# A change to a kernel

A Trainium2 kernel in raw Bass. Each change is traced through the code before it is run; then its result is given, and at the end why.

## The inputs

From the reference program:

~~~python
kernel_name = 'mk_lm_tower_d1_tok_ids768_r4_bb73b2'
~~~

The reference program's inputs, by name, type and shape:

~~~text
x: int32 [64, 128]
L0_tok_emb: float32 [50257, 192]
L0_attn_W_qkv: float32 [192, 4608]
L0_attn_b_qkv: float32 [4608]
L0_attn_W_proj: float32 [1536, 192]
L0_attn_b_proj: float32 [192]
L0_ffn_switch_w: float32 [192, 8]
L0_ffn_switch_b: float32 [8]
L0_ffn_w1: float32 [8, 192, 768]
L0_ffn_b1: float32 [8, 768]
L0_ffn_w2: float32 [8, 768, 192]
L0_ffn_b2: float32 [8, 192]
~~~

## The kernel

This version passes the check below. Parts that the changes do not touch are left out, as marked.

~~~python
from contextlib import ExitStack
import concourse.bass as bass
from concourse import mybir
ALU = mybir.AluOpType
ACT = mybir.ActivationFunctionType
AX = mybir.AxisListType
F32 = mybir.dt.float32
F16 = mybir.dt.float16
BF16 = mybir.dt.bfloat16
I32 = mybir.dt.int32
U16 = mybir.dt.uint16
U8 = mybir.dt.uint8
P = 128
B, T = 64, 128
N = B * T
D = 192
HEADS = 8
HD = HEADS * D
DH = D // 2
DT = D // 3
TQ = HD // P
GT = T // HEADS
G = N // GT
TG = G // P
CG = P // GT
UNIT = 2
CU = P // UNIT
CHUNKS = (G + 1 + CG - 1) // CG
E = 8
F = 768
FC = F // P
CAP = int(1.25 * N / E)
HALF = GT // 2
MS = 4
MU = MS * CG
FILLS = 8
EPS = 1e-5
NOWHERE = 65536.0
PAD = 65535
NCOL = 28
TILE = 32
SLOTS = 12 * TILE
SPARE = 3
GID, RANKZ, KIND = GT, GT + 1, GT + 2
FROM = GT + 4
BIG = FROM + GT
BYTES = BIG + 2
PAY = BYTES + 2 * T
def build(nc, x, emb, w_qkv, b_qkv, w_proj, b_proj, sw, sb_, w1, b1, w2, b2, out):
    ctx = ExitStack()
    with ctx:
        def sb(name, shape, dt=F32):
            return ctx.enter_context(nc.sbuf_tensor(name, shape, dt))
        def sem(name):
            return ctx.enter_context(nc.semaphore(name))
        bx_d = nc.dram_tensor("bx_d", (CHUNKS * P, 2 * D + 1), F32, kind="Internal").ap()
# ... lines 57 to 59 left out
        AREA = 2 * 3 * HD
        area = sb("area", [P, AREA])
        wqk_s = area[:, 0:3 * HD].rearrange("p (c n) -> p c n", c=3)
        wv_s = area[:, 3 * HD:9 * HD // 2].rearrange("p (c n) -> p c n", c=3)
        bv_s = area[:, 9 * HD // 2:11 * HD // 2]
        wproj_s = sb("wproj_s", [DH, 2 * HEADS, D])
        bproj_s = sb("bproj_s", [1, D])
        bqk_in = sb("bqk_in", [2 * TQ, P])
        bqk = sb("bqk", [P, 2, TQ])
# ... lines 69 to 72 left out
        WORK = 8192
        work = sb("work", [P, WORK])
        ident = sb("ident", [P, P])
        ident_h = sb("ident_h", [P, P], F16)
        ones = sb("ones", [P, P])
        ones_h = sb("ones_h", [P, P], F16)
# ... lines 79 to 83 left out
        lead_h = sb("lead_h", [P, P], F16)
        iota_ru = sb("iota_ru", [P, P], F16)
        iota_rb = sb("iota_rb", [P, P], F16)
# ... lines 87 to 93 left out
        row_i = sb("row_i", [P, 8], I32)
# ... lines 95 to 104 left out
        others = sb("others", [MU, MS, P], BF16)
        sides = sb("sides", [MU, 2, P], BF16)
# ... lines 107 to 127 left out
        slot_i = sb("slot_i", [P, 1], I32)
        pay = sb("pay", [P, TG, PAY], F16)
# ... lines 130 to 154 left out
        xt = sb("xt", [P, 3, P])
# ... lines 156 to 170 left out
        lnrow = sb("lnrow", [1, P])
# ... lines 172 to 180 left out
        banks = [ctx.enter_context(nc.psum_tensor(f"bank{i}", [P, 512], F32)) for i in range(8)]
        mm = banks[0:4]
        PV_BANK = (1, 3, 0, 2)
        ps_s = banks[4:6]
        ps_t = banks[6]
        ps_m = banks[7]
        ps_y = ps_m[:, 0:D]
        ps_xt = ps_t[:, 0:3 * P]
        ps_lnrow = ps_t[0:1, 3 * P:4 * P]
        ps_bqk = ps_s[1][:, 0:2 * TQ]
# ... lines 191 to 205 left out
        RB = 8
        NB = B // RB
# ... lines 208 to 211 left out
        def cut(base, n):
            a = used[0]
            used[0] += n
            assert used[0] <= base.shape[1]
            return base[:, a:a + n]
# ... lines 217 to 223 left out
        q_hi = at_q[:, 0:HEADS * P].rearrange("p (g j r) -> p g j r", g=CG, j=HEADS)
# ... lines 225 to 228 left out
        VP = used[0]
# ... lines 230 to 232 left out
        ot = at_q[0:DH, :].rearrange("p (h j t) -> p h j t", h=2, j=HEADS)
# ... lines 234 to 267 left out
        s_wqkv_in = sem("s_wqkv_in")
        s_wproj_in = sem("s_wproj_in")
        s_bqkv_in = sem("s_bqkv_in")
        s_bqk_mm = sem("s_bqk_mm")
        s_bv_mm = sem("s_bv_mm")
        s_bv = sem("s_bv")
        s_bqk = sem("s_bqk")
# ... lines 275 to 289 left out
        s_moved = sem("s_moved")
# ... lines 291 to 295 left out
        s_sides = sem("s_sides")
# ... lines 297 to 300 left out
        s_xt = sem("s_xt")
# ... lines 302 to 305 left out
        s_lnrow_mm = sem("s_lnrow_mm")
        s_lnrow = sem("s_lnrow")
# ... lines 308 to 324 left out
        s_fill_out = sem("s_fill_out")
# ... lines 326 to 332 left out
        s_extra = sem("s_extra")
# ... lines 334 to 358 left out
        s_yo_act = sem("s_yo_act")
        s_yo_dve = sem("s_yo_dve")
# ... lines 361 to 363 left out
        s_pool_steps = sem("s_pool_steps")
        block = ctx.enter_context(nc.Block())
        @block.sync
        def _(sp):
            sp.sem_inc(s_v_moved, 128)
            sp.sem_inc(s_bx_out, 16)
            sp.sem_inc(s_pt, 1)
            sp.sem_inc(s_cur_in, 16)
            sp.sem_inc(s_yo_act, 2)
            sp.sem_inc(s_yo_dve, 2)
            sp.dma_start(x_i[0:B, :], x).then_inc(s_x_in, 16)
            sp.dma_start(x_i[B:2 * B, :], x).then_inc(s_x_in, 16)
            for h in range(2):
                sp.dma_start(wv_s[DT * h:DT * (h + 1), :, :],
                             w_qkv[:, 2 * HD + h * HD // 2:2 * HD + (h + 1) * HD // 2].rearrange("(c p) n -> p c n", c=3)).then_inc(s_wqkv_in, 16)
            for h in range(2):
                sp.dma_start(wqk_s[DT * h:DT * (h + 1), :, :], w_qkv[:, h * HD:(h + 1) * HD].rearrange("(c p) n -> p c n", c=3)).then_inc(s_wqkv_in, 16)
            sp.wait_ge(s_moved, 16)
            sp.dma_start(w1_s[0:DH, 1, :, :], w1[:, DH:D, :].rearrange("e p f -> p e f")).then_inc(s_w1_in, 16)
            for h in range(2):
                sp.dma_start(w1_s[DH:DH + 1, h, :, :], b1.rearrange("(o e) f -> o e f", o=1)).then_inc(s_w1_in, 16)
            sp.dma_start(b2_s[:, :], b2).then_inc(s_w2_in, 16)
            sp.wait_ge(s_counts, 1)
            n = sp.value_load(counts_i[0:1, 0:1], min_val=1, max_val=CHUNKS)
            with sp.Fori(0, n) as c:
                for i in range(2):
                    sp.wait_ge(s_dve_tiles, c * 11 + 2 * i + 2)
                    sp.sem_inc(s_sp_steps, 1)
                    for j in (2 * i, 2 * i + 1, 2 * i + 4, 2 * i + 5):
                        sp.dma_start(bass.AP(work, VP + j * WORK, [[CG * WORK, GT], [D, CG], [1, D]]), vn[:, j * D:(j + 1) * D]).then_inc(s_v_moved, 16)
            for f in range(FC):
                sp.dma_start(w2_s[:, f, :, :], w2.rearrange("e (c p) d -> c p e d", p=P)[f]).then_inc(s_w2_in, 16)
            sp.wait_ge(s_bz, n)
            sp.sem_inc(s_sp_steps, 1)
            for i in range(FILLS):
                rows = N // FILLS
                sp.dma_start(out_rows[i * rows:(i + 1) * rows, :].rearrange("(p r) d -> p r d", p=P),
                             bz.rearrange("p (r d) -> p r d", r=1).to_broadcast([P, rows // P, D])).then_inc(s_fill_out, 16)
            sp.wait_ge(s_bx_out, n * 16 + 16)
            sp.sem_inc(s_sp_steps, 1)
            with sp.Fori(0, n) as j:
                sp.wait_ge(s_yo_mm, j * 4 + 4)
                sp.sem_inc(s_sp_steps, 1)
                sp.dma_start(bx[:, 0:2 * D + 1], bx_d[bass.ds(j * P, P), :]).then_inc(s_cur_in, 16)
            sp.wait_ge(s_cur_in, n * 16 + 16)
            sp.sem_inc(s_sp_steps, 1)
            sp.wait_ge(s_fill_out, 16 * FILLS)
            sp.nop()
        @block.gpsimd
        def _(pool):
            def iota(out_, pattern, base, mult_):
                return pool.iota(out_, pattern, base=base, channel_multiplier=mult_, allow_small_or_imprecise_dtypes=True)
            iota(row_i[:, 5:6], [[0, 1]], 0, 1)
            pool.memset(c128[:, :], 128.0)
            pool.memset(slot_i[:, :], int(NOWHERE))
            pool.drain().then_inc(s_rows_set, 1)
            iota(ibase[0:B, :], [[1, B]], 1, 0)
            iota(ibase[B:2 * B, :], [[1, B]], 1 + B, 0)
            pool.drain()
            pool.memset(reset_g[:, :, :], 1.0)
            pool.memset(ones_h[:, :], 1.0)
            pool.memset(ident_h[:, :], 0.0)
            pool.drain()
            pool.memset(reset_g[:, :, 0:1], 0.0)
            pool.affine_select(out=ident_h[:, :], in_=ident_h[:, :], compare_op=ALU.not_equal, fill=1.0, base=0,
                               pattern=[[-1, P]], channel_multiplier=1)
            pool.drain()
# ... lines 431 to 437 left out
            pool.tensor_copy(pay[:, :, GID], gid_h[:, :])
            pool.memset(pay[:, :, KIND + 1], 0.0)
            pool.memset(pay[:, :, BIG + 1], 0.0)
            iota(iota_ru[:, :], [[1, GT // UNIT], [0, UNIT], [GT // UNIT, CG]], 1, 0)
            iota(iota_rb[:, :], [[0, GT], [CG, CG]], 1, 0)
            iota(iota_1h[:, :], [[1, P]], 1, 0)
            iota(iota_c[:, :, :], [[0, 2], [1, T]], 1, 0)
            iota(iota_f[:, :], [[1, P]], 0, 0)
# ... lines 446 to 462 left out
            pool.memset(halfm[CU:P, :], -1.0)
            pool.drain()
            pool.memset(minus_half[:, :], -0.5)
            pool.memset(ones[:, :], 1.0)
            pool.memset(ident[:, :], 0.0)
            pool.memset(first[:, :], 0.0)
            pool.memset(lead_h[:, :], 0.0)
            pool.drain()
            pool.memset(xft[DH:DH + 1, 0, :], 1.0)
            pool.drain()
            pool.memset(m16[0:1, 0:1], float(GT))
            pool.memset(flags[:, 0:1], 1.0)
            pool.memset(first[0:1, :], 1.0)
            pool.affine_select(out=ident[:, :], in_=ident[:, :], compare_op=ALU.not_equal, fill=1.0, base=0,
                               pattern=[[-1, P]], channel_multiplier=1)
            for h in range(2):
                lead = lead_h[:, CU * h:CU * (h + 1)].rearrange("p (g k) -> p g k", g=CG)
                pool.affine_select(out=lead, in_=lead, compare_op=ALU.not_equal, fill=1.0, base=0,
                                   pattern=[[-1, CG], [-UNIT * CG, GT // UNIT]], channel_multiplier=1)
            pool.drain().then_inc(s_consts, 1)
            iota(iota_q8[:, :], [[MU, 2]], 0, 1)
            iota(slot_of[:, 0:1], [[0, 1]], 0, 1)
# ... lines 485 to 508 left out
            def deviation(s, count):
                pool.wait_ge(s_var, count)
                pool.sem_inc(s_pool_steps, 1)
                pool.tensor_scalar(s[:, 9:10], s[:, 7:8], EPS, None, ALU.add)
                pool.drain()
                pool.tensor_tensor(s[:, 8:9], s[:, 9:10], minus_half[:, :], ALU.pow).then_inc(s_dev, 1)
            pool.wait_ge(s_counts, 1)
            n = pool.value_load(counts_i[0:1, 0:1], min_val=1, max_val=CHUNKS)
            with pool.Fori(0, n) as c:
                pool.wait_ge(s_id, c + 1)
                pool.sem_inc(s_pool_steps, 1)
                pool.indirect_dma_start(emb_t[:, :], None, emb, bass.IndirectOffsetOnAxis(ap=idi[:, 0:1], axis=0)).then_inc(s_moved, 16)
                deviation(st, c * 2 + 1)
                deviation(st2, c * 2 + 2)
            def chunk_out():
                pool.indirect_dma_start(out_halves, bass.IndirectOffsetOnAxis(ap=slot_i[:, 0:1], axis=0), yo, None,
                                        bounds_check=2 * G - 1, oob_is_err=False).then_inc(s_moved, 16)
            pool.wait_ge(s_w2_in, 16 * (FC + 1))
            with pool.Fori(0, n) as j:
                pool.wait_ge(s_extra, j + 1)
                pool.sem_inc(s_pool_steps, 1)
                for t in range(SPARE):
                    e = pool.value_load(extra_i[0:1, t:t + 1], min_val=0, max_val=E - 1)
                    last = pool.tensor_copy(w2_x[:, t, :, :], w2_s[:, :, bass.ds(e, 1), :].rearrange("p f e d -> p f (e d)"))
                last.then_inc(s_w2_x, 1)
                pool.wait_ge(s_yo_act, j * 2 + 2)
                pool.sem_inc(s_pool_steps, 1)
                pool.wait_ge(s_yo_dve, j * 2 + 2)
                pool.sem_inc(s_pool_steps, 1)
                pool.wait_ge(s_fill_out, 16 * FILLS)
                chunk_out()
            pool.wait_ge(s_az, n)
            pool.sem_inc(s_pool_steps, 1)
            pool.tensor_copy(zt[:, :, :], az[:, :].rearrange("p (r d) -> p r d", r=1).to_broadcast([P, GT, D])).then_inc(s_zt, 1)
            pool.wait_ge(s_zt, 1)
            pool.wait_ge(s_zslot, n)
            pool.sem_inc(s_pool_steps, 1)
            pool.indirect_dma_start(out_groups, bass.IndirectOffsetOnAxis(ap=zslot_i[:, 0:1], axis=0),
                                    zt[:, :, :].rearrange("p r d -> p (r d)"), None,
                                    bounds_check=G - 1, oob_is_err=False).then_inc(s_z_out, 16)
            pool.indirect_dma_start(out_rows, bass.IndirectOffsetOnAxis(ap=bslot_i[0:GT, 0:1], axis=0),
                                    az[0:GT, :], None, bounds_check=N - 1, oob_is_err=False).then_inc(s_z_out, 16)
            pool.wait_ge(s_yo_act, n * 2 + 2)
            pool.sem_inc(s_pool_steps, 1)
            pool.wait_ge(s_yo_dve, n * 2 + 2)
            pool.sem_inc(s_pool_steps, 1)
            chunk_out()
            pool.wait_ge(s_moved, n * 32 + 16)
            pool.sem_inc(s_pool_steps, 1)
            pool.wait_ge(s_z_out, 32)
            pool.nop()
        @block.scalar
        def _(se):
            se.dma_start(bqk_in[:, :], b_qkv[0:2 * HD].rearrange("(t p) -> t p", p=P)).then_inc(s_bqkv_in, 16)
            se.dma_start(bv_s[0:1, :], b_qkv[2 * HD:3 * HD].rearrange("(o n) -> o n", o=1)).then_inc(s_bqkv_in, 16)
            se.dma_start(bproj_s[:, :], b_proj.rearrange("(o n) -> o n", o=1)).then_inc(s_small_in, 16)
            se.dma_start(wsw_s[0:DH, :, :], sw.rearrange("(h p) e -> p h e", h=2)).then_inc(s_small_in, 16)
# ... lines 566 to 573 left out
            last.then_inc(s_bytes, 1)
            se.wait_ge(s_bqk_mm, 1)
            se.copy(bqk[:, :, :].rearrange("p w t -> p (w t)"), ps_bqk).then_inc(s_bqk, 1)
            for i in range(4):
                se.wait_ge(s_bv_mm, i + 1)
                se.copy(bv_s[:, 384 * i:384 * (i + 1)], mm[i][:, 0:384]).then_inc(s_bv, 1)
            se.wait_ge(s_counts, 1)
            n = se.value_load(counts_i[0:1, 0:1], min_val=1, max_val=CHUNKS)
            with se.Fori(0, n) as c:
                se.wait_ge(s_rows_mm, c + 1)
                se.copy(rowp[:, :], ps_from).then_inc(s_rowp, 1)
                se.wait_ge(s_mult, c + 1)
                se.activation(lnm[:, 2:3], lnm[:, 0:1], ACT.Ln).then_inc(s_ln, 1)
                se.wait_ge(s_lnrow_mm, c + 1)
                se.copy(lnrow[:, :], ps_lnrow).then_inc(s_lnrow, 1)
                for w, dst in enumerate((q_lo, k_lo)):
                    se.wait_ge(s_tile_mm, c * 14 + 5 + w)
                    for m in range(4):
                        last = se.activation(dst[:, :, 2 * m, :], mm[2 * w][0:DT, P * m:P * (m + 1)].rearrange("p (r g) -> p g r", g=CG),
                                             ACT.Identity, bias=bqk[0:DT, w, 3 * m:3 * m + 1])
                    last.then_inc(s_act_tiles, 1)
                se.wait_ge(s_tile_mm, c * 14 + 9)
                for m in range(4):
                    last = se.activation(q_hi[:, :, 2 * m + 1, :], mm[0][:, P * m:P * (m + 1)].rearrange("p (r g) -> p g r", g=CG),
                                         ACT.Identity, bias=bqk[:, 0, 3 * m + 2:3 * m + 3])
                last.then_inc(s_act_tiles, 1)
                for half in range(2):
# ... lines 601 to 605 left out
                for half in range(2):
                    se.wait_ge(s_pt_mm, c * 2 + half + 1)
                    se.copy(pt[:, 4 * half:4 * half + 4, :].rearrange("p g a -> p (g a)"), ps_t[:, :]).then_inc(s_pt, 1)
                for i in range(2):
                    se.wait_ge(s_tile_mm, c * 14 + 11 + 2 * i)
                    se.copy(ot[:, 0, :, :].rearrange("p j (r g) -> p g j r", g=CG)[:, 4 * i:4 * i + 4],
                            mm[PV_BANK[2 * i]][0:DH, :].rearrange("p (g j r) -> p g j r", g=4, j=HEADS)).then_inc(s_act_tiles, 1)
                se.wait_ge(s_lmax, c + 1)
                se.activation(rt[:, 8:16], ps_l, ACT.Exp, bias=rt[:, 1:2], accum_out=rt[:, 2:3]).then_inc(s_lexp, 1)
# ... lines 615 to 617 left out
            def spare_first(t):
                e = se.value_load(extra_i[0:1, t:t + 1], min_val=0, max_val=E - 1)
                return se.copy(w1_x[:, t, :, :], w1_s[:, :, bass.ds(e, 1), :].rearrange("p h e f -> p h (e f)"))
            def gelu(j, g):
                for i in range(2):
                    se.wait_ge(s_h_mm, j * 6 + 2 * g + i + 1)
                    se.activation(hg[:, g % 2, 384 * i:384 * (i + 1)], mm[2 * (g % 2) + i][:, 0:384], ACT.Gelu).then_inc(s_hg, 1)
            def hidden_turned(j, g, parts):
                for i in range(parts):
                    se.wait_ge(s_ht_mm, j * 6 + 2 * g + i + 1)
                    se.copy(ht[:, 3 * i:3 * i + 3, :].rearrange("p f s -> p (f s)"), ps_s[i][:, 0:384]).then_inc(s_ht_act, 1)
            def out_stored(j, g):
                se.wait_ge(s_o_mm, j * 3 + g + 1)
                se.copy(o_sb[:, g, :], ps_o).then_inc(s_o_act, 1)
            se.wait_ge(s_w1_in, 64)
            with se.Fori(0, n) as j:
                se.activation(warm[:, :], ones[0:1, 0:1], ACT.Gelu)
                se.wait_ge(s_xs_mm, j + 1)
                se.copy(xs[0:DH, 0, :], ps_s[0][0:DH, 0:SLOTS]).then_inc(s_xs_act, 1)
                se.wait_ge(s_extra, j + 1)
                se.sem_inc(s_act_steps, 1)
                for t in range(SPARE - 1):
# ... lines 640 to 647 left out
                out_stored(j, 1)
                hidden_turned(j, 2, 1)
                out_stored(j, 2)
                se.wait_ge(s_moved, (n + j) * 16 + 16)
                for i in range(2):
                    se.wait_ge(s_yo_mm, j * 4 + 2 * i + 1)
                    se.copy(yo[:, 4 * i * D:(4 * i + 2) * D], mm[2 * i][:, 0:2 * D]).then_inc(s_yo_act, 1)
            se.nop()
        @block.tensor
        def _(pe):
            def over(a, m_, k_):
                return a.rearrange("p (a b) -> p a b", b=1).to_broadcast([P, m_, k_])
            pe.wait_ge(s_order, 1)
            pe.wait_ge(s_cls, 1)
            rank = ps_rank.rearrange("p (a t) -> p a t", a=3)
            for t in range(TG):
                pe.matmul(rank, before_h[:, :], cls[:, :, t:t + 1].to_broadcast([P, 3, TG]), start=t == 0, stop=False)
# ... lines 665 to 668 left out
            last.then_inc(s_rank_mm, 1)
            def turn_rows(src_, a, b):
                pe.transpose(a[0:DH, :], src_[:, 0:DH], ident[:, :])
                return pe.transpose(b[0:DH, :], src_[:, DH:D], ident[:, :])
            def run_idle(k):
                for i in range(k):
                    pe.matmul(mm[3][:, :], ones_h[:, :], pay[:, :, :].rearrange("p t k -> p (t k)")[:, 0:512], start=True, stop=True)
            pe.wait_ge(s_bytes, 1)
            pe.wait_ge(s_consts, 1)
            pe.wait_ge(s_counts, 1)
            n = pe.value_load(counts_i[0:1, 0:1], min_val=1, max_val=CHUNKS)
            pe.wait_ge(s_bqkv_in, 32)
            pe.transpose(ps_bqk, bqk_in[:, :], ident[0:2 * TQ, 0:2 * TQ]).then_inc(s_bqk_mm, 1)
            for i in range(4):
                pe.matmul(mm[i][:, 0:384], ones[0:1, :], bv_s[0:1, 384 * i:384 * (i + 1)], start=True, stop=True).then_inc(s_bv_mm, 1)
            pe.wait_ge(s_bv, 4)
            with pe.Fori(0, n) as c:
                pe.wait_ge(s_pick, c + 1)
                for t in range(TG):
# ... lines 688 to 693 left out
                for t in range(TG):
                    last = pe.matmul(ps_zrow, gid_h[:, t:t + 1].to_broadcast([P, GT]), pick_z[:, t, :], start=t == 0, stop=t == TG - 1)
                last.then_inc(s_zl_mm, 1)
                run_idle(6)
                pe.wait_ge(s_lnm, c + 1)
                pe.matmul(ps_lnrow, lnm[:, 3:4], ident[:, :], start=True, stop=True).then_inc(s_lnrow_mm, 1)
                run_idle(6)
                pe.wait_ge(s_sides, c + 1)
                pe.wait_ge(s_lnrow, c + 1)
                for half in range(2):
                    pe.matmul(ps_s[half][:, :], sides[:, half, :], others[:, :, :].rearrange("p s n -> p (s n)"), start=True, stop=False,
                              skip_group_check=True)
                    pe.matmul(ps_s[half][:, :], ones[0:1, :], lnrow[:, :].rearrange("p (r g j) -> p g r j", g=CG, j=1)[:, 4 * half:4 * half + 4].to_broadcast([1, 4, GT, HEADS]),
                              start=False, stop=False, skip_group_check=True)
                pe.wait_ge(s_moved, c * 16 + 16)
                run_idle(10)
                pe.wait_ge(s_wqkv_in, 64)
                pe.wait_ge(s_xn, c + 1)
                for h in range(2):
                    for t in range(3):
                        last = pe.matmul(ps_xt[DT * h:DT * (h + 1), P * t:P * (t + 1)], xn[:, DT * t:DT * (t + 1)], ident[:, :], start=True, stop=True)
                last.then_inc(s_xt_mm, 1)
                pe.wait_ge(s_xt, c + 1)
                lower, upper = slice(0, DT), slice(DT, P)
                for i in range(2):
                    vs = slice(384 * i, 384 * (i + 1))
                    for t in range(3):
                        a_ = pe.matmul(mm[i][:, 0:384], xt[lower, t, :], wv_s[lower, t, vs], start=t == 0, stop=t == 2)
                        b_ = pe.matmul(mm[2 + i][:, 0:384], xt[upper, t, :], wv_s[upper, t, vs], start=t == 0, stop=t == 2)
                    a_.then_inc(s_tile_mm, 1)
                    b_.then_inc(s_tile_mm, 1)
                for y in range(3):
                    pe.wait_ge(s_dve_tiles, c * 11 + 2 * y + 2)
                    if y == 2:
                        pe.wait_ge(s_act_tiles, c * 5 + 2)
                    for m in range(4):
                        fs = slice(P * (3 * m + y), P * (3 * m + y + 1))
                        os = slice(P * m, P * (m + 1))
                        for t in range(3):
                            a_ = pe.matmul(mm[y % 2][:, os], wqk_s[lower, t, fs], xt[lower, t, :], start=t == 0, stop=t == 2)
                            b_ = pe.matmul(mm[2 + y % 2][:, os], wqk_s[upper, t, fs], xt[upper, t, :], start=t == 0, stop=t == 2)
                    a_.then_inc(s_tile_mm, 1)
                    b_.then_inc(s_tile_mm, 1)
                pe.wait_ge(s_act_tiles, c * 5 + 3)
                pe.wait_ge(s_dve_tiles, c * 11 + 9)
                for half in range(2):
                    for h, (q_, k_) in enumerate(((q_hi, at_k[:, 0:HEADS * P]), (q_lo, at_k[0:DT, HEADS * P:2 * HEADS * P]))):
                        for g in range(4 * half, 4 * half + 4):
                            last = pe.matmul(ps_s[half][:, P * (g % 4):P * (g % 4 + 1)], q_[:, g, :, :].rearrange("p j r -> p (j r)"),
                                             k_[:, P * g:P * (g + 1)], start=False, stop=h == 1, skip_group_check=True)
                    last.then_inc(s_s_mm, 1)
                for half in range(2):
                    pe.wait_ge(s_p, c * 2 + half + 1)
                    pe.wait_ge(s_pt, c * 2 + half + 1)
                    for g in range(4 * half, 4 * half + 4):
# ... lines 749 to 772 left out
                pe.matmul(ps_l, xft[:, 0, :], wsw_s[:, 0, :], start=True, stop=False)
                pe.matmul(ps_l, xft[0:DH, 1, :], wsw_s[0:DH, 1, :], start=False, stop=True).then_inc(s_l_mm, 1)
                run_idle(5)
                pe.wait_ge(s_route, c + 1)
                pe.matmul(ps_cum, lower_h[:, :], onehot[:, :], start=True, stop=True)
                pe.matmul(ps_cnt, ones_h[:, :], onehot[:, :], start=True, stop=True).then_inc(s_cnt_mm, 1)
                pe.wait_ge(s_bx, c + 1)
                pe.matmul(ps_z0, first[:, :], bx[:, :], start=True, stop=True).then_inc(s_z0_mm, 1)
# ... lines 781 to 783 left out
            def first_of(g, t, h, i):
                k_ = DH + h
                fs = slice(384 * i, 384 * (i + 1))
                return w1_s[0:k_, h, 4 * g + t, fs] if g < 2 else w1_x[0:k_, t, h, fs]
            def second_of(g, t, f):
                return w2_s[:, f, 4 * g + t, :] if g < 2 else w2_x[:, t, f, :]
            def tiles(g):
                return 4 if g < 2 else SPARE
            def hidden(g):
                for i in range(2):
                    bank = mm[2 * (g % 2) + i]
                    for h in range(2):
                        for t in range(tiles(g)):
                            a = P * g + TILE * t
                            last = pe.matmul(bank[TILE * t:TILE * (t + 1), 0:384], xs[0:DH + h, h, a:a + TILE], first_of(g, t, h, i),
                                             start=h == 0, stop=h == 1)
                    last.then_inc(s_h_mm, 1)
            def turn_hidden(j, g):
                for i in range(2):
                    pe.wait_ge(s_hg, j * 6 + 2 * g + i + 1)
                    for f in range(3):
                        last = pe.transpose(ps_s[i][:, P * f:P * (f + 1)], hg[:, g % 2, P * (3 * i + f):P * (3 * i + f + 1)], ident[:, :])
                    last.then_inc(s_ht_mm, 1)
            def expert_out(g):
                for f in range(FC):
                    for t in range(tiles(g)):
                        last = pe.matmul(ps_o[TILE * t:TILE * (t + 1), :], ht[:, f, TILE * t:TILE * (t + 1)], second_of(g, t, f),
                                         start=f == 0, stop=f == FC - 1)
                last.then_inc(s_o_mm, 1)
            def rows_out(i, lhs, rhs, opened):
                for a in range(2):
                    r = 2 * i + a
                    last = pe.matmul(mm[i][:, D * a:D * (a + 1)], lhs[:, 2 * r:2 * r + 2, :].rearrange("p h u -> p (h u)"), rhs,
                                     start=not opened and a == 0, stop=opened, skip_group_check=True)
                return last
            with pe.Fori(0, n) as j:
# ... lines 820 to 856 left out
                pe.matmul(ps_c0, back[:, 0, 0:1].to_broadcast([P, P]), o_sb[:, 0, :], start=False, stop=False)
                pe.matmul(ps_c0, back[:, 1, 0:1].to_broadcast([P, P]), o_sb[:, 1, :], start=False, stop=True).then_inc(s_acc3_mm, 1)
                for i in range(2):
                    rows_out(i, sel_b, bm, False)
# ... lines 861 to 868 left out
                pe.wait_ge(s_o_act, j * 3 + 3)
                pe.matmul(ps_acc, back[:, 2, :], o_sb[:, 2, :], start=False, stop=True).then_inc(s_acc_mm, 1)
                pe.wait_ge(s_c, j + 1)
                pe.wait_ge(s_sel_k, j + 1)
                for i in range(4):
                    rows_out(i, sel_k, acc, True).then_inc(s_yo_mm, 1)
            pe.nop()
        @block.vector
        def _(dve):
            def then(ins):
                dve.drain()
            def over(a, dims):
                return a.to_broadcast([P] + dims)
            dve.memset(x_pad[:, :], PAD)
            dve.wait_ge(s_rows_set, 1)
            r0 = row_i[:, 0:1]
            dve.tensor_scalar(row_i[:, 6:7], row_i[:, 5:6], CG - 1, 4, ALU.bitwise_and, ALU.logical_shift_left)
            then(dve.tensor_scalar(row_i[:, 7:8], row_i[:, 5:6], 3, None, ALU.arith_shift_right))
            then(dve.tensor_tensor(r0, row_i[:, 6:7], row_i[:, 7:8], ALU.add))
            dve.tensor_scalar(row_i[:, 1:2], r0, 1, None, ALU.bitwise_and)
            dve.tensor_scalar(row_i[:, 2:3], r0, GT - 1, None, ALU.bitwise_and)
            dve.tensor_scalar(row_i[:, 3:4], r0, 1, None, ALU.arith_shift_right)
# ... lines 891 to 901 left out
            def blk(t, k):
                return t[:, offs[k]:offs[k + 1]].rearrange("p (r i) -> p r i", r=RB)
# ... lines 904 to 953 left out
            then(dve.tensor_scalar(tot_i[:, 0:1], tot[:, 1:2], ab[:, 2 * TG:2 * TG + 1], float(CU - CG), ALU.add, ALU.add))
            dve.tensor_scalar(counts_i[0:1, 0:1], tot_i[0:1, 0:1], 6, None, ALU.arith_shift_right).then_inc(s_counts, 1)
            dve.scalar_tensor_tensor(out=zr[:, :], in0=rank[:, 2, :], scalar=1.0, in1=clf[:, 2, :], op0=ALU.add, op1=ALU.mult)
            dve.tensor_scalar(mz[:, :], tot[:, 2:3], float(GT), None, ALU.mult)
            dve.drain()
            n = dve.value_load(counts_i[0:1, 0:1], min_val=1, max_val=CHUNKS)
            def norm(dst, src_, s, count):
                then(dve.bn_stats(s[:, 0:6], src_))
                dve.bn_aggr(s[:, 6:8], s[:, 0:6]).then_inc(s_var, 1)
                dve.wait_ge(s_dev, count)
                return dve.tensor_scalar(dst, src_, s[:, 6:7], s[:, 8:9], ALU.subtract, ALU.mult)
            def turned(dst):
                return dve.tensor_copy(dst[0:DH, :, :], ps_m[0:DH, D:D + 2 * P].rearrange("p (h t) -> p h t", h=2))
            lower, upper = slice(0, DT), slice(DT, P)
            def biased(dst, src_, b_):
                k_ = src_.shape[0]
                return dve.tensor_tensor(dst.rearrange("p g j r -> p j g r"), src_.rearrange("p (j r g) -> p j g r", j=4, g=CG),
                                         b_.rearrange("p (j o u) -> p j o u", o=1, u=1).to_broadcast([k_, 4, CG, GT]), ALU.add)
            dve.wait_ge(s_bqk, 1)
            dve.wait_ge(s_consts, 1)
            with dve.Fori(0, n) as c:
# ... lines 975 to 1007 left out
                dve.tensor_tensor(sides[:, :, :], units[:, :, :].rearrange("p (o j) k -> p o (j k)", o=1).to_broadcast([MU, 2, P]),
                                  nbq[:, :].rearrange("p (q o) -> p q o", o=1).to_broadcast([MU, 2, P]), ALU.mult).then_inc(s_sides, 1)
                dve.wait_ge(s_zl_mm, c + 1)
                dve.tensor_copy(zl[:, :], ps_zl)
                dve.tensor_copy(zl_row[:, :], ps_zrow)
                dve.wait_ge(s_ln, c + 1)
                dve.tensor_tensor(lnm[:, 3:4], lnm[:, 2:3], lnm[:, 1:2], ALU.add).then_inc(s_lnm, 1)
                dve.wait_ge(s_moved, c * 16 + 16)
                then(dve.tensor_scalar(h_cur[:, :], emb_t[:, :], match[:, :], None, ALU.mult))
                norm(xn[:, :], h_cur[:, :], st, c * 2 + 1).then_inc(s_xn, 1)
                dve.wait_ge(s_xt_mm, c + 1)
                dve.tensor_copy(xt[:, :, :].rearrange("p t a -> p (t a)"), ps_xt).then_inc(s_xt, 1)
                dve.wait_ge(s_bv, 4)
                dve.wait_ge(s_v_moved, c * 128 + 128)
                for k, i in enumerate((0, 2, 1, 3)):
                    dve.wait_ge(s_tile_mm, c * 14 + k + 1)
                    vs = slice(384 * i, 384 * (i + 1))
                    dve.tensor_tensor(vn[:, vs], mm[i][:, 0:384], bv_s[:, vs], ALU.add).then_inc(s_dve_tiles, 1)
                for w, dst in enumerate((q_hi, k_hi)):
                    dve.wait_ge(s_tile_mm, c * 14 + 5 + w)
                    biased(dst[lower, :, 0:HEADS:2, :], mm[2 * w][upper, :], bqk[upper, w, 0:TQ:3]).then_inc(s_dve_tiles, 1)
                for w, (hi, lo) in enumerate(((q_hi, q_lo), (k_hi, k_lo))):
                    dve.wait_ge(s_tile_mm, c * 14 + 7 + w)
                    biased(hi[upper, :, 0:HEADS:2, :], mm[2 * w + 1][lower, :], bqk[lower, w, 1:TQ:3])
                    biased(lo[:, :, 1:HEADS:2, :], mm[2 * w + 1][upper, :], bqk[upper, w, 1:TQ:3]).then_inc(s_dve_tiles, 1)
                dve.wait_ge(s_tile_mm, c * 14 + 10)
                biased(k_hi[:, :, 1:HEADS:2, :], mm[2][:, :], bqk[:, 1, 2:TQ:3]).then_inc(s_dve_tiles, 1)
                for half in range(2):
                    gs = slice(4 * half, 4 * half + 4)
# ... lines 1037 to 1046 left out
                    dve.tensor_tensor(ex[:, gs, :], ex[:, gs, :], over(sm[:, 3, gs].rearrange("p (g o) -> p g o", o=1), [4, P]), ALU.mult).then_inc(s_p, 1)
                for i in range(2):
                    dve.wait_ge(s_tile_mm, c * 14 + 12 + 2 * i)
                    dve.tensor_copy(ot[:, 1, :, :].rearrange("p j (r g) -> p g j r", g=CG)[:, 4 * i:4 * i + 4],
                                    mm[PV_BANK[2 * i + 1]][0:DH, :].rearrange("p (g j r) -> p g j r", g=4, j=HEADS)).then_inc(s_dve_tiles, 1)
                dve.wait_ge(s_y_mm, c + 1)
                then(dve.tensor_tensor(h1[:, :], h_cur[:, :], ps_y, ALU.add))
# ... lines 1054 to 1096 left out
            def paired(a):
                return a.rearrange("p (r h) -> p h r", h=2)
            def halves(a):
                return a.rearrange("p (h r) -> p h r", h=2)
            with dve.Fori(0, n) as j:
# ... lines 1102 to 1159 left out
                dve.wait_ge(s_ht_mm, j * 6 + 6)
                dve.tensor_copy(ht[:, 3:6, :].rearrange("p f s -> p (f s)"), ps_s[1][:, 0:384]).then_inc(s_ht_dve, 1)
                dve.wait_ge(s_acc3_mm, j + 1)
                then(dve.scalar_tensor_tensor(out=dz[:, :], in0=ps_c0, scalar=p0, in1=xp0[:, :], op0=ALU.mult, op1=ALU.subtract))
# ... lines 1164 to 1186 left out
                dve.drain()
                dve.wait_ge(s_acc_mm, j + 1)
                dve.scalar_tensor_tensor(out=acc, in0=ps_acc, scalar=prob, in1=xp, op0=ALU.mult, op1=ALU.subtract).then_inc(s_c, 1)
                dve.wait_ge(s_moved, (n + j) * 16 + 16)
                dve.tensor_copy(slot_i[:, :], sc[:, 20:21])
                for i in range(2):
                    dve.wait_ge(s_yo_mm, j * 4 + 2 * i + 2)
                    dve.tensor_copy(yo[:, (4 * i + 2) * D:(4 * i + 4) * D], mm[2 * i + 1][:, 0:2 * D]).then_inc(s_yo_dve, 1)
                then(dve.tensor_copy(cur[:, :], cols[:, bass.ds(j + 1, 1), :].rearrange("p o k -> p (o k)")))
                dve.tensor_scalar(perm[:, :], iota_s[:, :], cur[:, 24:25], None, ALU.is_equal).then_inc(s_perm, 1)
                dve.sem_inc(s_cur, 1)
            dve.nop()
_INS = ["x", "L0_tok_emb", "L0_attn_W_qkv", "L0_attn_b_qkv", "L0_attn_W_proj", "L0_attn_b_proj",
        "L0_ffn_switch_w", "L0_ffn_switch_b", "L0_ffn_w1", "L0_ffn_b1", "L0_ffn_w2", "L0_ffn_b2"]
def kernel(**inputs):
# ... lines 1202 to 1206 left out
    for name in _INS:
        a = _np.ascontiguousarray(inputs[name])
        arrays[f"in_{name}"] = a
        args.append(nc.dram_tensor(f"in_{name}", a.shape, mybir.dt.from_np(a.dtype), kind="ExternalInput").ap())
    args.append(nc.dram_tensor("out_0", (B, T, D), F32, kind="ExternalOutput").ap())
# ... lines 1212 to 1215 left out
~~~

## The check

Each version is built for the chip and then run in the instruction-level simulator with its race detector on. The run must end, and the outputs must be finite and agree with the reference within bounds. A version can fail by a data race, a semaphore race, a deadlock, NaN or inf, wrong values, a read of memory that it has not written, or a refusal by the build. The simulator fills memory that was never written with NaN and refuses most reads of bytes that still belong to an earlier tile.

## Change 1, to the kernel above

~~~diff
--- before.py
+++ after.py
@@ -62,6 +62,8 @@
         wqk_s = area[:, 0:3 * HD].rearrange("p (c n) -> p c n", c=3)
         wv_s = area[:, 3 * HD:9 * HD // 2].rearrange("p (c n) -> p c n", c=3)
         bv_s = area[:, 9 * HD // 2:11 * HD // 2]
+        XT_R = 11 * HD // 2
+        xt_r = area[:, XT_R:XT_R + 3 * P].rearrange("p (t a) -> p t a", t=3)
         wproj_s = sb("wproj_s", [DH, 2 * HEADS, D])
         bproj_s = sb("bproj_s", [1, D])
         bqk_in = sb("bqk_in", [2 * TQ, P])
@@ -413,7 +415,7 @@
         def _(pool):
             def iota(out_, pattern, base, mult_):
                 return pool.iota(out_, pattern, base=base, channel_multiplier=mult_, allow_small_or_imprecise_dtypes=True)
-            iota(row_i[:, 5:6], [[0, 1]], 0, 1)
+            iota(row_i[:, 0:1], [[0, 1]], 0, 1)
             pool.memset(c128[:, :], 128.0)
             pool.memset(slot_i[:, :], int(NOWHERE))
             pool.drain().then_inc(s_rows_set, 1)
@@ -423,7 +425,11 @@
             pool.memset(reset_g[:, :, :], 1.0)
             pool.memset(ones_h[:, :], 1.0)
             pool.memset(ident_h[:, :], 0.0)
-            pool.drain()
+            pool.memset(ident[:, :], 0.0)
+            pool.memset(ones[:, :], 1.0)
+            pool.drain()
+            pool.affine_select(out=ident[:, :], in_=ident[:, :], compare_op=ALU.not_equal, fill=1.0, base=0,
+                               pattern=[[-1, P]], channel_multiplier=1)
             pool.memset(reset_g[:, :, 0:1], 0.0)
             pool.affine_select(out=ident_h[:, :], in_=ident_h[:, :], compare_op=ALU.not_equal, fill=1.0, base=0,
                                pattern=[[-1, P]], channel_multiplier=1)
@@ -438,8 +444,8 @@
             pool.tensor_copy(pay[:, :, GID], gid_h[:, :])
             pool.memset(pay[:, :, KIND + 1], 0.0)
             pool.memset(pay[:, :, BIG + 1], 0.0)
-            iota(iota_ru[:, :], [[1, GT // UNIT], [0, UNIT], [GT // UNIT, CG]], 1, 0)
-            iota(iota_rb[:, :], [[0, GT], [CG, CG]], 1, 0)
+            iota(iota_ru[:, :], [[1, CU], [0, UNIT]], 1, 0)
+            iota(iota_rb[:, :], [[CG, CG], [0, GT]], 1, 0)
             iota(iota_1h[:, :], [[1, P]], 1, 0)
             iota(iota_c[:, :, :], [[0, 2], [1, T]], 1, 0)
             iota(iota_f[:, :], [[1, P]], 0, 0)
@@ -463,8 +469,6 @@
             pool.memset(halfm[CU:P, :], -1.0)
             pool.drain()
             pool.memset(minus_half[:, :], -0.5)
-            pool.memset(ones[:, :], 1.0)
-            pool.memset(ident[:, :], 0.0)
             pool.memset(first[:, :], 0.0)
             pool.memset(lead_h[:, :], 0.0)
             pool.drain()
@@ -473,12 +477,8 @@
             pool.memset(m16[0:1, 0:1], float(GT))
             pool.memset(flags[:, 0:1], 1.0)
             pool.memset(first[0:1, :], 1.0)
-            pool.affine_select(out=ident[:, :], in_=ident[:, :], compare_op=ALU.not_equal, fill=1.0, base=0,
-                               pattern=[[-1, P]], channel_multiplier=1)
-            for h in range(2):
-                lead = lead_h[:, CU * h:CU * (h + 1)].rearrange("p (g k) -> p g k", g=CG)
-                pool.affine_select(out=lead, in_=lead, compare_op=ALU.not_equal, fill=1.0, base=0,
-                                   pattern=[[-1, CG], [-UNIT * CG, GT // UNIT]], channel_multiplier=1)
+            pool.affine_select(out=lead_h[:, :].rearrange("p (h u) -> p h u", h=2), in_=lead_h[:, :].rearrange("p (h u) -> p h u", h=2),
+                               compare_op=ALU.not_equal, fill=1.0, base=0, pattern=[[0, 2], [-UNIT, CU]], channel_multiplier=1)
             pool.drain().then_inc(s_consts, 1)
             iota(iota_q8[:, :], [[MU, 2]], 0, 1)
             iota(slot_of[:, 0:1], [[0, 1]], 0, 1)
@@ -589,12 +589,12 @@
                 for w, dst in enumerate((q_lo, k_lo)):
                     se.wait_ge(s_tile_mm, c * 14 + 5 + w)
                     for m in range(4):
-                        last = se.activation(dst[:, :, 2 * m, :], mm[2 * w][0:DT, P * m:P * (m + 1)].rearrange("p (r g) -> p g r", g=CG),
+                        last = se.activation(dst[:, :, 2 * m, :], mm[2 * w][0:DT, P * m:P * (m + 1)].rearrange("p (g r) -> p g r", g=CG),
                                              ACT.Identity, bias=bqk[0:DT, w, 3 * m:3 * m + 1])
                     last.then_inc(s_act_tiles, 1)
                 se.wait_ge(s_tile_mm, c * 14 + 9)
                 for m in range(4):
-                    last = se.activation(q_hi[:, :, 2 * m + 1, :], mm[0][:, P * m:P * (m + 1)].rearrange("p (r g) -> p g r", g=CG),
+                    last = se.activation(q_hi[:, :, 2 * m + 1, :], mm[0][:, P * m:P * (m + 1)].rearrange("p (g r) -> p g r", g=CG),
                                          ACT.Identity, bias=bqk[:, 0, 3 * m + 2:3 * m + 3])
                 last.then_inc(s_act_tiles, 1)
                 for half in range(2):
@@ -608,7 +608,7 @@
                     se.copy(pt[:, 4 * half:4 * half + 4, :].rearrange("p g a -> p (g a)"), ps_t[:, :]).then_inc(s_pt, 1)
                 for i in range(2):
                     se.wait_ge(s_tile_mm, c * 14 + 11 + 2 * i)
-                    se.copy(ot[:, 0, :, :].rearrange("p j (r g) -> p g j r", g=CG)[:, 4 * i:4 * i + 4],
+                    se.copy(ot[:, 0, :, 64 * i:64 * i + 64].rearrange("p j (g r) -> p g j r", r=GT),
                             mm[PV_BANK[2 * i]][0:DH, :].rearrange("p (g j r) -> p g j r", g=4, j=HEADS)).then_inc(s_act_tiles, 1)
                 se.wait_ge(s_lmax, c + 1)
                 se.activation(rt[:, 8:16], ps_l, ACT.Exp, bias=rt[:, 1:2], accum_out=rt[:, 2:3]).then_inc(s_lexp, 1)
@@ -658,6 +658,10 @@
             def over(a, m_, k_):
                 return a.rearrange("p (a b) -> p a b", b=1).to_broadcast([P, m_, k_])
             pe.wait_ge(s_order, 1)
+            pe.wait_ge(s_bqkv_in, 32)
+            pe.transpose(ps_bqk, bqk_in[:, :], ident[0:2 * TQ, 0:2 * TQ]).then_inc(s_bqk_mm, 1)
+            for i in range(4):
+                pe.matmul(mm[i][:, 0:384], ones[0:1, :], bv_s[0:1, 384 * i:384 * (i + 1)], start=True, stop=True).then_inc(s_bv_mm, 1)
             pe.wait_ge(s_cls, 1)
             rank = ps_rank.rearrange("p (a t) -> p a t", a=3)
             for t in range(TG):
@@ -670,18 +674,15 @@
             def turn_rows(src_, a, b):
                 pe.transpose(a[0:DH, :], src_[:, 0:DH], ident[:, :])
                 return pe.transpose(b[0:DH, :], src_[:, DH:D], ident[:, :])
-            def run_idle(k):
+            def run_idle(k, bank=mm[3]):
                 for i in range(k):
-                    pe.matmul(mm[3][:, :], ones_h[:, :], pay[:, :, :].rearrange("p t k -> p (t k)")[:, 0:512], start=True, stop=True)
+                    pe.matmul(bank[:, :], ones_h[:, :], pay[:, :, :].rearrange("p t k -> p (t k)")[:, 0:512], start=True, stop=True)
             pe.wait_ge(s_bytes, 1)
             pe.wait_ge(s_consts, 1)
+            pe.wait_ge(s_bqk, 1)
+            pe.wait_ge(s_bv, 4)
             pe.wait_ge(s_counts, 1)
             n = pe.value_load(counts_i[0:1, 0:1], min_val=1, max_val=CHUNKS)
-            pe.wait_ge(s_bqkv_in, 32)
-            pe.transpose(ps_bqk, bqk_in[:, :], ident[0:2 * TQ, 0:2 * TQ]).then_inc(s_bqk_mm, 1)
-            for i in range(4):
-                pe.matmul(mm[i][:, 0:384], ones[0:1, :], bv_s[0:1, 384 * i:384 * (i + 1)], start=True, stop=True).then_inc(s_bv_mm, 1)
-            pe.wait_ge(s_bv, 4)
             with pe.Fori(0, n) as c:
                 pe.wait_ge(s_pick, c + 1)
                 for t in range(TG):
@@ -694,34 +695,28 @@
                 for t in range(TG):
                     last = pe.matmul(ps_zrow, gid_h[:, t:t + 1].to_broadcast([P, GT]), pick_z[:, t, :], start=t == 0, stop=t == TG - 1)
                 last.then_inc(s_zl_mm, 1)
-                run_idle(6)
+                run_idle(17)
+                pe.wait_ge(s_moved, c * 16 + 16)
                 pe.wait_ge(s_lnm, c + 1)
                 pe.matmul(ps_lnrow, lnm[:, 3:4], ident[:, :], start=True, stop=True).then_inc(s_lnrow_mm, 1)
-                run_idle(6)
-                pe.wait_ge(s_sides, c + 1)
+                run_idle(9)
+                pe.wait_ge(s_wqkv_in, 64)
                 pe.wait_ge(s_lnrow, c + 1)
-                for half in range(2):
-                    pe.matmul(ps_s[half][:, :], sides[:, half, :], others[:, :, :].rearrange("p s n -> p (s n)"), start=True, stop=False,
-                              skip_group_check=True)
-                    pe.matmul(ps_s[half][:, :], ones[0:1, :], lnrow[:, :].rearrange("p (r g j) -> p g r j", g=CG, j=1)[:, 4 * half:4 * half + 4].to_broadcast([1, 4, GT, HEADS]),
-                              start=False, stop=False, skip_group_check=True)
-                pe.wait_ge(s_moved, c * 16 + 16)
-                run_idle(10)
-                pe.wait_ge(s_wqkv_in, 64)
                 pe.wait_ge(s_xn, c + 1)
                 for h in range(2):
                     for t in range(3):
                         last = pe.matmul(ps_xt[DT * h:DT * (h + 1), P * t:P * (t + 1)], xn[:, DT * t:DT * (t + 1)], ident[:, :], start=True, stop=True)
                 last.then_inc(s_xt_mm, 1)
-                pe.wait_ge(s_xt, c + 1)
+                pe.wait_ge(s_xt, c * 2 + 1)
                 lower, upper = slice(0, DT), slice(DT, P)
                 for i in range(2):
                     vs = slice(384 * i, 384 * (i + 1))
                     for t in range(3):
-                        a_ = pe.matmul(mm[i][:, 0:384], xt[lower, t, :], wv_s[lower, t, vs], start=t == 0, stop=t == 2)
-                        b_ = pe.matmul(mm[2 + i][:, 0:384], xt[upper, t, :], wv_s[upper, t, vs], start=t == 0, stop=t == 2)
+                        a_ = pe.matmul(mm[i][:, 0:384], xt_r[lower, t, :], wv_s[lower, t, vs], start=t == 0, stop=t == 2)
+                        b_ = pe.matmul(mm[2 + i][:, 0:384], xt_r[upper, t, :], wv_s[upper, t, vs], start=t == 0, stop=t == 2)
                     a_.then_inc(s_tile_mm, 1)
                     b_.then_inc(s_tile_mm, 1)
+                pe.wait_ge(s_xt, c * 2 + 2)
                 for y in range(3):
                     pe.wait_ge(s_dve_tiles, c * 11 + 2 * y + 2)
                     if y == 2:
@@ -734,6 +729,13 @@
                             b_ = pe.matmul(mm[2 + y % 2][:, os], wqk_s[upper, t, fs], xt[upper, t, :], start=t == 0, stop=t == 2)
                     a_.then_inc(s_tile_mm, 1)
                     b_.then_inc(s_tile_mm, 1)
+                pe.wait_ge(s_sides, c + 1)
+                for half in range(2):
+                    pe.matmul(ps_s[half][:, :], sides[:, half, :], others[:, :, :].rearrange("p s n -> p (s n)"), start=True, stop=False,
+                              skip_group_check=True)
+                    pe.matmul(ps_s[half][:, :], ones[0:1, :], lnrow[:, :].rearrange("p (g r j) -> p g r j", g=CG, j=1)[:, 4 * half:4 * half + 4].to_broadcast([1, 4, GT, HEADS]),
+                              start=False, stop=False, skip_group_check=True)
+                run_idle(4, ps_m)
                 pe.wait_ge(s_act_tiles, c * 5 + 3)
                 pe.wait_ge(s_dve_tiles, c * 11 + 9)
                 for half in range(2):
@@ -742,6 +744,7 @@
                             last = pe.matmul(ps_s[half][:, P * (g % 4):P * (g % 4 + 1)], q_[:, g, :, :].rearrange("p j r -> p (j r)"),
                                              k_[:, P * g:P * (g + 1)], start=False, stop=h == 1, skip_group_check=True)
                     last.then_inc(s_s_mm, 1)
+                run_idle(12)
                 for half in range(2):
                     pe.wait_ge(s_p, c * 2 + half + 1)
                     pe.wait_ge(s_pt, c * 2 + half + 1)
@@ -882,9 +885,6 @@
             dve.memset(x_pad[:, :], PAD)
             dve.wait_ge(s_rows_set, 1)
             r0 = row_i[:, 0:1]
-            dve.tensor_scalar(row_i[:, 6:7], row_i[:, 5:6], CG - 1, 4, ALU.bitwise_and, ALU.logical_shift_left)
-            then(dve.tensor_scalar(row_i[:, 7:8], row_i[:, 5:6], 3, None, ALU.arith_shift_right))
-            then(dve.tensor_tensor(r0, row_i[:, 6:7], row_i[:, 7:8], ALU.add))
             dve.tensor_scalar(row_i[:, 1:2], r0, 1, None, ALU.bitwise_and)
             dve.tensor_scalar(row_i[:, 2:3], r0, GT - 1, None, ALU.bitwise_and)
             dve.tensor_scalar(row_i[:, 3:4], r0, 1, None, ALU.arith_shift_right)
@@ -967,7 +967,7 @@
             lower, upper = slice(0, DT), slice(DT, P)
             def biased(dst, src_, b_):
                 k_ = src_.shape[0]
-                return dve.tensor_tensor(dst.rearrange("p g j r -> p j g r"), src_.rearrange("p (j r g) -> p j g r", j=4, g=CG),
+                return dve.tensor_tensor(dst.rearrange("p g j r -> p j g r"), src_.rearrange("p (j g r) -> p j g r", j=4, g=CG),
                                          b_.rearrange("p (j o u) -> p j o u", o=1, u=1).to_broadcast([k_, 4, CG, GT]), ALU.add)
             dve.wait_ge(s_bqk, 1)
             dve.wait_ge(s_consts, 1)
@@ -1016,6 +1016,7 @@
                 then(dve.tensor_scalar(h_cur[:, :], emb_t[:, :], match[:, :], None, ALU.mult))
                 norm(xn[:, :], h_cur[:, :], st, c * 2 + 1).then_inc(s_xn, 1)
                 dve.wait_ge(s_xt_mm, c + 1)
+                dve.tensor_copy(xt_r.rearrange("p t (r g) -> p t g r", g=CG), ps_xt.rearrange("p (t g r) -> p t g r", t=3, g=CG)).then_inc(s_xt, 1)
                 dve.tensor_copy(xt[:, :, :].rearrange("p t a -> p (t a)"), ps_xt).then_inc(s_xt, 1)
                 dve.wait_ge(s_bv, 4)
                 dve.wait_ge(s_v_moved, c * 128 + 128)
@@ -1047,7 +1048,7 @@
                     dve.tensor_tensor(ex[:, gs, :], ex[:, gs, :], over(sm[:, 3, gs].rearrange("p (g o) -> p g o", o=1), [4, P]), ALU.mult).then_inc(s_p, 1)
                 for i in range(2):
                     dve.wait_ge(s_tile_mm, c * 14 + 12 + 2 * i)
-                    dve.tensor_copy(ot[:, 1, :, :].rearrange("p j (r g) -> p g j r", g=CG)[:, 4 * i:4 * i + 4],
+                    dve.tensor_copy(ot[:, 1, :, 64 * i:64 * i + 64].rearrange("p j (g r) -> p g j r", r=GT),
                                     mm[PV_BANK[2 * i + 1]][0:DH, :].rearrange("p (g j r) -> p g j r", g=4, j=HEADS)).then_inc(s_dve_tiles, 1)
                 dve.wait_ge(s_y_mm, c + 1)
                 then(dve.tensor_tensor(h1[:, :], h_cur[:, :], ps_y, ALU.add))
~~~

### Trace

1. Hunks in order.
 - New view `xt_r` on `area`, columns from `XT_R`, 3*P wide.
 - Pool: the iota goes to `row_i[:, 0:1]`; `ident` and `ones` are built earlier; `iota_ru`, `iota_rb` and `lead_h` get new patterns.
 - ACT and DVE: `(r g)` views become `(g r)` for q, k and `ot`.
 - PE: the `ps_bqk` transpose and bias matmuls move up behind `s_order`; waits on `s_bqk` and `s_bv` are placed before the loop; the idle counts change, and one idle run targets `ps_m`; the `sides`/`others`/`lnrow` matmuls move behind the q/k matmuls.
 - DVE: three row instructions go; a second copy out of `ps_xt` fills `xt_r`; `s_xt` now counts 2 per trip.

2. Space and bounds. HD = 1536, so `XT_R` = 8448 and the view ends at 8832; `AREA` = 9216. `bv_s` ends at 8448. There is no overlap with `wqk_s` (0:4608), `wv_s` (4608:6912) or `bv_s` (6912:8448). No growth in SBUF. Whether hidden views reuse `area` is left out. A reuse as second-phase weight storage would come after the first loop, when `xt_r` is dead.

3. Row order. CG = 8, GT = 16. Before, r0 = ((p & 7) << 4) + (p >> 3), so p = r*8+g carried logical row g*16+r. Now p is the logical row. Pool writes column 0 and drains into `s_rows_set`; DVE waits `s_rows_set` before reading `r0`. Column 5 is no longer written; the printed readers of columns 5 to 7 are exactly the removed lines. Lines 891 to 901 are left out, so a further reader cannot be excluded there.

4. Iotas. Old `iota_ru` at p = (2a+u)*8+g was 1+a+8g, that is 1 + logical//2. New `[[1, 64], [0, 2]]` gives 1 + p//2: 1,1,2,2,...,64,64. Old `iota_rb` was 1+8g at (r,g); new gives 1+8g for 16 columns each. Both are the same function of the logical row and fill 128 columns.

5. `lead_h`. Old fill stood at p = g+16k for unit g*8+k, the physical place of token r = 2k. New fill stands at p = 2u for both halves. Unit 9 is g=1, k=1: old p = 17, logical row 16+2 = 18; new p = 18. They agree. The memset is followed by a drain before the select.

6. Is `ident` complete when the moved transpose reads it? Pool clears `ident` and `ones`, drains, runs the select on `ident`, then reaches the printed `pool.drain()` after the `ident_h` select. The PE gate is `pe.wait_ge(s_order, 1)`, whose increment is left out. All Pool lines up to that drain are printed and carry only `s_rows_set`. An increment by Pool must therefore come after the drain and cover both tensors. `before_h`, read next by PE, has no other printed gate than `s_order` and `s_cls`. The issuer itself is not shown, so a residue stays.

7. Moved bias matmuls. `bv_s[0:1]` and `bqk_in` land with `s_bqkv_in` = 32. ACT overwrites `bv_s` part i only after `s_bv_mm` reaches i+1, and the matmul's completion carries that increment. The ACT copy of `ps_bqk` reads bank 5 while PE goes on with the rank matmuls. Is `ps_rank` in that bank? Its definition is left out. After that, `pe.wait_ge(s_bqk, 1)` and `pe.wait_ge(s_bv, 4)` precede the loop, so no loop write to `ps_s[1]` or `mm` can meet these ACT reads. No cycle: ACT waits for PE here, and PE waits for ACT only after it has issued all five instructions.

8. `xt_r`. DVE copies `ps_xt` with (t g r) to position r*8+g within each t. Partition and three free dims, fp32, PSUM to SBUF: legal. Thus V output row r*8+g is logical g*16+r. The unchanged store of `vn` uses `[[CG*WORK, GT], [D, CG], [1, D]]`, sending source row r*8+g to work partition r*8+j, column block g. That needs exactly this order; `xt` itself stays in natural order for q and k.

9. Counts of `s_xt`: trip 0 gives 1 then 2, trip 1 gives 3 then 4. PE waits c*2+1 before V and c*2+2 before q/k. Both increments come from DVE, which the Trainium skill's PSUM page calls strict FIFO, so value 1 means the `xt_r` copy. DVE rewrites `xt_r` in trip c+1 only after it has waited V's `s_tile_mm` of trip c, so the readers are done. No printed wait elsewhere uses `s_xt`.

10. Q, k and `ot` views. Moving operand `xt` has columns p = g*16+r, so bank columns per m are (g r); both the ACT activations and `biased` now split them so. `ot[..., 64*i:64*i+64]` with r=16 holds groups 4i..4i+3, columns g*16+r, matching the natural row order of `h_cur` in `h1`. Every printed q/k/ot place is changed: q_lo, k_lo, q_hi on ACT, `biased` on DVE, both `ot` copies.

11. Moved score opening. `sides` is gated by `s_sides`, `lnrow` by the earlier `s_lnrow`. The opening matmul has start=True over the whole bank, then lnrow and q·k add with start=False. The idle run between them writes `ps_m`, another bank, so it does not clear the bits. The lnrow view (g r j) puts row g*16+r at group g, token r, as the keys need. DVE overwrites `sides` only in the next trip, after its use of this trip's scores.

12. Does `run_idle(4, ps_m)` hit a reader of bank 7? It stands after `s_dve_tiles` c*11+6, a point at which DVE has passed `zl`, `zl_row` and all of the previous trip. ACT's read of `ps_l` belongs to the previous trip, closed by `s_act_tiles` c*5+2 in the y == 2 branch. `ps_y` is written later and must open its own group; those lines are left out.

13. `run_idle(12)` writes `mm[3]`. DVE's last reads of it before that idle run fill parts of `k_hi` and `k_lo`, increment 8 of the trip; PE has waited for c*11+9 = 4+2+2+1. PV matmuls come after on the same queue. The 17 and 9 at the trip top follow `s_bv` in trip 0, and stand where idle runs stood.

14. Can the earlier `s_moved` wait hang? Pool's gather needs `s_id`, which DVE makes for the ids it then waits on through `s_moved`; `s_lnm` is earlier on DVE than that wait. ACT's `s_lnrow` needs only PE's lnrow matmul. Nothing there waits on a later PE step.

15. Weighing. The riskiest new access is PE's early read of `ident`, closed by the printed Pool drain if Pool raises `s_order`. Next is bank 5 during the rank matmuls, undecided by printed lines. The permutation is carried through consistently wherever it is printed. The forecast is a pass, with some doubt about hidden row or bank uses.

Verdict before the run: it passes the check (chance of passing: 77 in 100).

### Result

The version passed the check. It also gave the right result on a Trainium2 chip.

## Why change 1 passed

A near version failed with a data race:

~~~text
PsumBankConflict: PSUM bank conflict (core 0): Activation READ(bank6) and the earlier PE WRITE(bank6) both use PSUM bank 6, partitions 0-31, and nothing orders them: the earlier instruction is PE instruction #62 and engine Activation is only synchronized with PE instructions through #50.
Prior Instruction I-783 :  PE Matmult out=[dt.float32@bank6_set+256:[[512, 64], [1, 128]]] in=[dt.float32@ident_set:[[128, 128], [1, 128]], dt.float32@xn_set+128:[[192, 128], [1, 64]]] start_tensor_calc=True stop_tensor_calc=True tile_size=(128, 64) tile_position=(0, 0) 
[cut]
~~~

From that version to this one (the hunks that bear on the fault; 5 others are left out):

~~~diff
--- before.py
+++ after.py
@@ -706,4 +702,5 @@
                 run_idle(9)
                 pe.wait_ge(s_wqkv_in, 64)
+                pe.wait_ge(s_lnrow, c + 1)
                 pe.wait_ge(s_xn, c + 1)
                 for h in range(2):
@@ -734,5 +731,4 @@
                     b_.then_inc(s_tile_mm, 1)
                 pe.wait_ge(s_sides, c + 1)
-                pe.wait_ge(s_lnrow, c + 1)
                 for half in range(2):
                     pe.matmul(ps_s[half][:, :], sides[:, half, :], others[:, :, :].rearrange("p s n -> p (s n)"), start=True, stop=False,
~~~

The place where the near version broke is bank 6. `ps_xt = ps_t[:, 0:3 * P]` and `ps_lnrow = ps_t[0:1, 3 * P:4 * P]` share it, and ACT reads the second with `se.copy(lnrow[:, :], ps_lnrow)`. The change moves the `sides`/`lnrow` score matmuls behind the q/k matmuls, but leaves `pe.wait_ge(s_lnrow, c + 1)` ahead of the six `ps_xt` matmuls.

In the near version that wait went down with its consumer. The message's PE write starts at bank 6 offset 256, reads `xn_set+128` and covers 64 partitions: h=0, t=2 of the `ps_xt` loop. ACT was synchronized through PE #50. The lnrow matmul, nine idle matmuls and three `ps_xt` matmuls fit 50, 51 to 59, and 60 to 62. The message names only an Activation read; the lnrow copy is the one printed Activation read between its wait for that lnrow matmul and its next wait for PE.

The columns differ (256:384 against 384:512), but bank and partitions 0-31 are the same. Both the message and the PSUM page of the Trainium skill make that the conflict, not the address. `s_xn` does not help: DVE raises it without waiting on that copy. The restored wait orders copy before write. The near version on a chip: not run.

The trace in hindsight. The forecast rested on the consistent row order (steps 3 to 5, 8 and 10) and the counts in steps 9, 12 and 13, which recount correctly. The deciding bank was missed: step 11 takes "`lnrow` by the earlier `s_lnrow`" as a data gate only, and no step sets ACT's `ps_lnrow` read against PE's `ps_xt` writes. Steps 3, 6, 7 and 12 leaned on left-out lines; the pass shows no fault there in the runs made: no wrong row column, no unready `ident`, no reported bank 5 conflict, no damage to `ps_y`.

To carry over. When a matmul moves later and its wait could move with it, check whether that wait also kept another engine's PSUM read apart from writes to other columns of the same bank and quadrant.
